# Loading the first self-attention stacks in two halves, and moving the second-chunk query/key projections into the first maximum sweep

A Trainium2 kernel in raw Bass, reviewed for correctness before it was run.

## The reference

~~~python
import numpy as np
import jax
import jax.numpy as jnp
def _softmax(x, axis=-1):
    return jax.nn.softmax(x, axis=axis)
def _gelu(x):
    return jax.nn.gelu(x, approximate=True)
def _silu(x):
    return jax.nn.silu(x)
def _sigmoid(x):
    return jax.nn.sigmoid(x)
def _layernorm(x, axis=-1, eps=1e-05):
    m = jnp.mean(x, axis=axis, keepdims=True)
    v = jnp.var(x, axis=axis, keepdims=True)
    return (x - m) / jnp.sqrt(v + eps)
def _scatter_add(tgt, idx, src, axis=0):
    return tgt.at[idx].add(src)
def _segment_sum(src, seg, n):
    return jax.ops.segment_sum(src, seg, n)
kernel_name = 'mk_decoder_preln_d1_seqx_r4_629cdf'
def setup_inputs(seed: int=0):
    np.random.seed(seed)
    _w = jnp.asarray
    def _rec_inputs():
        import jax
        import jax.numpy as jnp
        _rk = jax.random.key(seed)
        x = 7.22e-05 + 1 * jax.random.normal(jax.random.fold_in(_rk, 1), (1, 2048, 256), jnp.float32)
        _lenS = 2048 - jax.random.randint(jax.random.fold_in(_rk, 7), (1,), 0, max(1, 2048 // 4) + 1, jnp.int32)
        _lenS2 = 1601 - jax.random.randint(jax.random.fold_in(_rk, 8), (1,), 0, max(1, 1601 // 4) + 1, jnp.int32)
        _ctx_1024P = jax.random.normal(jax.random.fold_in(_rk, 11), (1, 16, 256), jnp.float32)
        _ctx_1024c = jax.random.dirichlet(jax.random.fold_in(_rk, 511), 0.3 * jnp.ones((16,), jnp.float32), (1, 1601))
        _ctx_1024t = jnp.einsum('bsk,bkd->bsd', _ctx_1024c, _ctx_1024P)
        _ctx_1024t = _ctx_1024t * jax.lax.rsqrt(jnp.mean(jnp.square(_ctx_1024t)) + 1e-12) * 0.953939
        ctx_1024 = 4.13588e-05 + 0.999923 * (_ctx_1024t + 0.3 * jax.random.normal(jax.random.fold_in(_rk, 611), (1, 1601, 256), jnp.float32))
        return (x, ctx_1024)
    x, ctx_1024 = _rec_inputs()
    def _L0_attn_setup():
        import jax, jax.numpy as jnp
        import numpy as np
        B, T, D_MODEL, N_HEADS = (2, 512, 256, 16)
        key = jax.random.key(seed)
        ks = jax.random.split(key, 5)
        w_scale = 0.02
        return {'x': jax.random.normal(ks[0], (B, T, D_MODEL), jnp.float32), 'Wq': jax.random.normal(ks[1], (D_MODEL, D_MODEL), jnp.float32) * w_scale, 'Wk': jax.random.normal(ks[2], (D_MODEL, D_MODEL), jnp.float32) * w_scale, 'Wv': jax.random.normal(ks[3], (D_MODEL, D_MODEL), jnp.float32) * w_scale, 'Wo': jax.random.normal(ks[4], (D_MODEL, D_MODEL), jnp.float32) * w_scale}
    _L0_attn_all = _L0_attn_setup()
    _L0_attn_in = {k: v for k, v in _L0_attn_all.items() if k in ('Wq', 'Wk', 'Wv', 'Wo')}
    del _L0_attn_all
    def _L0_xattn_setup():
        import jax, jax.numpy as jnp
        import numpy as np
        N_HEAD, MODEL_DIM, KEY_DIM, VALUE_DIM = (16, 256, 64, 64)
        B, S = (4, 512)
        EPS = 1e-05
        TEMP = float(np.sqrt(KEY_DIM))
        key = jax.random.key(seed)
        ks = jax.random.split(key, 12)
        d = {'query': jax.random.normal(ks[0], (B, S, MODEL_DIM), jnp.float32), 'key': jax.random.normal(ks[1], (B, S, MODEL_DIM), jnp.float32), 'value': jax.random.normal(ks[2], (B, S, MODEL_DIM), jnp.float32), 'Wq': jax.random.normal(ks[3], (MODEL_DIM, N_HEAD * KEY_DIM), jnp.float32) * np.sqrt(2.0 / (MODEL_DIM + KEY_DIM)), 'bq': jnp.zeros((N_HEAD * KEY_DIM,), jnp.float32), 'Wk': jax.random.normal(ks[4], (MODEL_DIM, N_HEAD * KEY_DIM), jnp.float32) * np.sqrt(2.0 / (MODEL_DIM + KEY_DIM)), 'bk': jnp.zeros((N_HEAD * KEY_DIM,), jnp.float32), 'Wv': jax.random.normal(ks[5], (MODEL_DIM, N_HEAD * VALUE_DIM), jnp.float32) * np.sqrt(2.0 / (MODEL_DIM + VALUE_DIM)), 'bv': jnp.zeros((N_HEAD * VALUE_DIM,), jnp.float32), 'Wo': jax.random.normal(ks[6], (N_HEAD * VALUE_DIM, MODEL_DIM), jnp.float32) * np.sqrt(2.0 / (N_HEAD * VALUE_DIM + MODEL_DIM)), 'bo': jnp.zeros((MODEL_DIM,), jnp.float32), 'ln_gamma': jnp.ones((MODEL_DIM,), jnp.float32), 'ln_beta': jnp.zeros((MODEL_DIM,), jnp.float32)}
        return d
    _L0_xattn_all = _L0_xattn_setup()
    _L0_xattn_in = {k: v for k, v in _L0_xattn_all.items() if k in ('Wq', 'bq', 'Wk', 'bk', 'Wv', 'bv', 'Wo', 'bo', 'ln_gamma', 'ln_beta')}
    del _L0_xattn_all
    def _L0_ffn_setup():
        import jax, jax.numpy as jnp
        import numpy as np
        FEATURES = 256
        D_IN = 256
        def fp8_gemm_optimized(x, input_scale, kernel, kernel_scale):
            s_in = input_scale[0]
            s_k = kernel_scale[0]
            x_q = (x.astype(jnp.float32) / s_in).astype(jnp.float8_e4m3fn)
            k_q = (kernel.astype(jnp.float32) / s_k).astype(jnp.float8_e4m3fn)
            y = jnp.dot(x_q.astype(jnp.float32), k_q.astype(jnp.float32), preferred_element_type=jnp.float32)
            return y * (s_in * s_k)
        key = jax.random.key(seed)
        kx, kk, kb = jax.random.split(key, 3)
        x = jax.random.normal(kx, (4, 2048, D_IN), dtype=jnp.float32)
        limit = np.sqrt(6.0 / (D_IN + FEATURES)).astype(np.float32)
        kernel = jax.random.uniform(kk, (D_IN, FEATURES), dtype=jnp.float32, minval=-limit, maxval=limit).astype(jnp.bfloat16)
        input_scale = jnp.ones((1,), dtype=jnp.float32)
        kernel_scale = jnp.ones((1,), dtype=jnp.float32)
        bias = jnp.zeros((FEATURES,), dtype=jnp.bfloat16)
        return {'x': x, 'kernel': kernel, 'input_scale': input_scale, 'kernel_scale': kernel_scale, 'bias': bias}
    _L0_ffn_all = _L0_ffn_setup()
    _L0_ffn_in = {k: v for k, v in _L0_ffn_all.items() if k in ('kernel', 'input_scale', 'kernel_scale', 'bias')}
    del _L0_ffn_all
    return {'x': x, 'ctx_1024': ctx_1024, 'L0_attn_Wq': _L0_attn_in['Wq'], 'L0_attn_Wk': _L0_attn_in['Wk'], 'L0_attn_Wv': _L0_attn_in['Wv'], 'L0_attn_Wo': _L0_attn_in['Wo'], 'L0_xattn_Wq': _L0_xattn_in['Wq'], 'L0_xattn_bq': _L0_xattn_in['bq'], 'L0_xattn_Wk': _L0_xattn_in['Wk'], 'L0_xattn_bk': _L0_xattn_in['bk'], 'L0_xattn_Wv': _L0_xattn_in['Wv'], 'L0_xattn_bv': _L0_xattn_in['bv'], 'L0_xattn_Wo': _L0_xattn_in['Wo'], 'L0_xattn_bo': _L0_xattn_in['bo'], 'L0_xattn_ln_gamma': _L0_xattn_in['ln_gamma'], 'L0_xattn_ln_beta': _L0_xattn_in['ln_beta'], 'L0_ffn_kernel': _L0_ffn_in['kernel'], 'L0_ffn_input_scale': _L0_ffn_in['input_scale'], 'L0_ffn_kernel_scale': _L0_ffn_in['kernel_scale'], 'L0_ffn_bias': _L0_ffn_in['bias']}
def reference(x, ctx_1024, L0_attn_Wq, L0_attn_Wk, L0_attn_Wv, L0_attn_Wo, L0_xattn_Wq, L0_xattn_bq, L0_xattn_Wk, L0_xattn_bk, L0_xattn_Wv, L0_xattn_bv, L0_xattn_Wo, L0_xattn_bo, L0_xattn_ln_gamma, L0_xattn_ln_beta, L0_ffn_kernel, L0_ffn_input_scale, L0_ffn_kernel_scale, L0_ffn_bias):
    import jax
    import jax.numpy as jnp
    def _L0_attn_ref(x, Wq, Wk, Wv, Wo):
        import jax, jax.numpy as jnp
        import numpy as np
        B, T, D_MODEL, N_HEADS = (2, 512, 256, 16)
        Bv, Tv, _ = x.shape
        H = N_HEADS
        D = D_MODEL // H
        q = (x @ Wq.T).reshape(Bv, Tv, H, D).transpose(0, 2, 1, 3)
        k = (x @ Wk.T).reshape(Bv, Tv, H, D).transpose(0, 2, 1, 3)
        v = (x @ Wv.T).reshape(Bv, Tv, H, D).transpose(0, 2, 1, 3)
        scale = jnp.sqrt(jnp.asarray(D, jnp.float32))
        scores = jnp.einsum('bhqd,bhkd->bhqk', q, k) / scale
        slopes = jnp.asarray([2.0 ** (-8.0 * h / H) for h in range(1, H + 1)], jnp.float32)
        pos = jnp.arange(Tv)
        dist = jnp.abs(pos[None, :] - pos[:, None]).astype(jnp.float32)
        bias = -dist[None, :, :] * slopes[:, None, None]
        causal_mask = jnp.triu(jnp.ones((Tv, Tv), dtype=bool), 1)
        bias = jnp.where(causal_mask[None, :, :], -jnp.inf, bias)
        scores = scores + bias[None]
        attn = jax.nn.softmax(scores, axis=-1)
        out = jnp.einsum('bhqk,bhkd->bhqd', attn, v)
        out = out.transpose(0, 2, 1, 3).reshape(Bv, Tv, D_MODEL)
        return out @ Wo.T
    def _L0_xattn_ref(query, key, value, Wq, bq, Wk, bk, Wv, bv, Wo, bo, ln_gamma, ln_beta):
        import jax, jax.numpy as jnp
        import numpy as np
        N_HEAD, MODEL_DIM, KEY_DIM, VALUE_DIM = (16, 256, 64, 64)
        B, S = (4, 512)
        EPS = 1e-05
        TEMP = float(np.sqrt(KEY_DIM))
        b, sq, _ = query.shape
        residual = query
        q = (query @ Wq + bq).reshape(b, sq, N_HEAD, KEY_DIM)
        k = (key @ Wk + bk).reshape(b, key.shape[1], N_HEAD, KEY_DIM)
        v = (value @ Wv + bv).reshape(b, value.shape[1], N_HEAD, VALUE_DIM)
        scores = jnp.einsum('bqhd,bkhd->bhqk', q, k) / TEMP
        attn = jax.nn.softmax(scores, axis=-1)
        out = jnp.einsum('bhqk,bkhd->bqhd', attn, v).reshape(b, sq, N_HEAD * VALUE_DIM)
        out = out @ Wo + bo + residual
        mu = jnp.mean(out, axis=-1, keepdims=True)
        var = jnp.var(out, axis=-1, keepdims=True)
        return (out - mu) * jax.lax.rsqrt(var + EPS) * ln_gamma + ln_beta
    def _L0_ffn_ref(x, kernel, input_scale, kernel_scale, bias):
        import jax, jax.numpy as jnp
        import numpy as np
        FEATURES = 256
        D_IN = 256
        def fp8_gemm_optimized(x, input_scale, kernel, kernel_scale):
            s_in = input_scale[0]
            s_k = kernel_scale[0]
            x_q = (x.astype(jnp.float32) / s_in).astype(jnp.float8_e4m3fn)
            k_q = (kernel.astype(jnp.float32) / s_k).astype(jnp.float8_e4m3fn)
            y = jnp.dot(x_q.astype(jnp.float32), k_q.astype(jnp.float32), preferred_element_type=jnp.float32)
            return y * (s_in * s_k)
        dtype = jnp.bfloat16
        x = x.astype(dtype)
        orig_shape = x.shape
        x2 = x.reshape(-1, x.shape[-1])
        y = fp8_gemm_optimized(x2, input_scale, kernel, kernel_scale)
        y = y.astype(dtype) + bias
        return y.reshape(orig_shape[:-1] + (FEATURES,))
    x = x + _L0_attn_ref(_layernorm(x, axis=-1), L0_attn_Wq, L0_attn_Wk, L0_attn_Wv, L0_attn_Wo)
    x = x + _L0_xattn_ref(_layernorm(x, axis=-1), ctx_1024, ctx_1024, L0_xattn_Wq, L0_xattn_bq, L0_xattn_Wk, L0_xattn_bk, L0_xattn_Wv, L0_xattn_bv, L0_xattn_Wo, L0_xattn_bo, L0_xattn_ln_gamma, L0_xattn_ln_beta)
    x = x + _L0_ffn_ref(_layernorm(x, axis=-1), L0_ffn_kernel, L0_ffn_input_scale, L0_ffn_kernel_scale, L0_ffn_bias)
    return x
_drawn_inputs = setup_inputs
def setup_inputs(seed=0):
    import zlib
    import numpy as np
    out = dict(_drawn_inputs(seed))
    spreads = {'L0_xattn_bq': (0.0, 0.295),
     'L0_xattn_bk': (0.0, 0.8),
     'L0_xattn_bv': (0.0, 0.1),
     'L0_xattn_bo': (0.0, 0.1),
     'L0_xattn_ln_gamma': (1.0, 0.2),
     'L0_xattn_ln_beta': (0.0, 0.1),
     'L0_ffn_bias': (0.0, 0.1)}
    factors = {'L0_attn_Wq': 8.0, 'L0_attn_Wk': 8.0}
    for name, (base, spread) in spreads.items():
        noise = np.random.default_rng([zlib.crc32(name.encode()), seed]).standard_normal(out[name].shape)
        drawn = base * np.exp(spread * noise) if base else spread * noise
        out[name] = jnp.asarray(drawn.astype(out[name].dtype))
    for name, factor in factors.items():
        out[name] = (out[name] * factor).astype(out[name].dtype)
    return out
~~~

## The kernel before

This version passed the check below.

Parts that the change does not touch are left out, as marked.

~~~python
from collections import namedtuple
from contextlib import ExitStack
import numpy as np
import concourse.bass as bass
from concourse import mybir
F32, F32R = mybir.dt.float32, mybir.dt.float32r
BF16, F16, I32 = mybir.dt.bfloat16, mybir.dt.float16, mybir.dt.int32
ALU, ACT, AX = mybir.AluOpType, mybir.ActivationFunctionType, mybir.AxisListType
P = 128
T, D, S = 2048, 256, 1601
NT = T // P
DC = D // P
H = 16
DH1, DH2 = D // H, 64
NS, NFULL = -(-S // P), S // P
SE = S + S % 2
BQ = 512
NB, TB = T // BQ, BQ // P
LN_EPS = 1e-5
ROWS_LAG = 3
FOLD_LAG, TURN_LAG, OUT_LAG = 2, 2, 2
SUMS_LAG, PROJECT_LAG, LAST_PROJECT_LAG = 4, TB + 7, TB + 3
SELF_RING = 7
CROSS_RING, NSCORES = 3, 4
NW, NP_WEIGHTS = 5, 11
TAIL_AT, TAIL_APART = (1, 4, 7, 10, 13, 15, 17), 3
MASKED = -1.0e30
# ... lines 28 to 30 left out
HP = 2
NP = H // HP
HT = TB // 2
HALF = P // HP
SLOPES, SHIFT, OWN, USED = 0, 1, 3, 3 + 3 * DH1
VW, COL = DH1 + 1, 32
NSTACK = 3
KEY_ROWS = 3 * H
SELF_SCALE, CROSS_SCALE = 1.0 / DH1 ** 0.5, 1.0 / DH2 ** 0.5
QUARTER = (SE // 4) // 2 * 2
CROSS_CHUNKS = [(k0, min(SE, k0 + QUARTER) if k0 < 3 * QUARTER else SE, min(S, k0 + QUARTER) if k0 < 3 * QUARTER else S)
                for k0 in range(0, 4 * QUARTER, QUARTER)]
KEY_BLOCKS = [(k0, min(S, k0 + BQ)) for k0 in range(0, S, BQ)]
NK = len(KEY_BLOCKS)
APART = NSCORES // HP * P
VALUE_TILES = [(t0, min(NS, t0 + TB)) for t0 in range(0, NS, TB)]
# ... lines 47 to 79 left out
class Order:
    def __init__(self):
        self.stages, self.banks, self.soon, self.step = [], 0, [], 0
        self.pending, self.batch = [], []
        self.build()
    def put(self, kind, *at, banks=0):
        self.stages.append(Stage(kind, at, self.banks))
        self.banks += banks
# ... lines 88 to 95 left out
    def sweep1(self, p, blocks=range(NB), waits=False):
# ... lines 97 to 105 left out
        last = [(0, what) for _, what in made]
        return steps + (last if waits else [(0, lambda: self.after(ROWS_LAG, last[-1][1]))])
    def values(self):
        for _ in range(2):
# ... lines 110 to 145 left out
    def pair_sweep1(self, p, blocks=range(NB), waits=False):
# ... lines 147 to 155 left out
        last = [(0, what) for _, what in made]
        return steps + (last if waits else [(0, lambda: self.after(ROWS_LAG, last[-1][1]))])
    def pair_values(self):
        for _ in range(len(self.pending) or 1):
# ... lines 160 to 241 left out
    def mingled(self, steps, others):
        every = len(steps) // (len(others) + 1)
        merged = []
        for n, step in enumerate(steps):
            merged.append(step)
            if n % every == every - 1 and n // every < len(others):
                merged.append(others[n // every])
        return merged
    def overlap_first(self, main, sides):
        for b, side in enumerate(sides):
            self.interleave([m for m in main if m[2] == b], side, start=0.0, end=0.9)
    def build(self):
        put = self.put
        def turn(b):
            for c in range(DC):
                put("turn", b, c, banks=1)
        put("x_load", 0), put("x_load", 1), put("weights_load")
        for b in range(2, NB):
            put("x_load", b)
        put("fill", 0), put("fill", 1)
        put("norm", 0), turn(0)
        for b in range(NB):
            if b + 1 < NB:
                put("norm", b + 1)
            for name in "qk":
                put("queries_keys", b, name, 0, banks=1)
            if b + 1 < NB:
                turn(b + 1)
        put("stacks", 0), put("stacks", 1)
        for b in range(NB):
            for name in "qk":
                for c in range(1, DC):
                    put("queries_keys", b, name, c, banks=1)
        value_steps = [(1, lambda b=b, half=half: put("self_values", b, half, banks=1)) for b in range(NB)
                       for half in range(2)]
        early, late = range(NB // 2), range(NB // 2, NB)
        self.interleave([(w, step, 0) for w, step in self.sweep1(0, early, waits=True)], value_steps, start=0.0)
        first = self.sweep2(0)
        self.interleave([m for m in first if m[2] in early], self.sweep1(0, late, waits=True), start=0.0)
        put("fill", 2), put("stacks", 2)
        for p in range(NP):
            if 0 < p < NP - 2:
                put("stacks", p + 2)
            if p == NP - NSTACK:
                put("cross_load")
            if p == 0:
                self.interleave([m for m in first if m[2] in late], self.sweep1(1), start=0.0, end=0.95)
            elif p < NP - 1:
                context = []
                if p == NP - 2:
                    context = [(1, lambda b=b, c=c: put("context_turn", b, c, banks=1))
                               for b in range(-(-S // BQ)) for c in range(DC)]
                main = self.sweep2(p)
                self.spread(main, self.mingled(self.sweep1(p + 1), context), [n for n in range(len(main)) if n % 3 < 2])
            else:
                self.interleave(self.sweep2(p), [])
        while self.pending or self.soon:
            self.values()
        def now(steps):
# ... lines 301 to 363 left out
def _decoder(nc, ctx, A, out):
    def sb(name, shape, dt, stack=ctx):
        return stack.enter_context(nc.sbuf_tensor(name, shape, dt))
    def sem(name):
        return ctx.enter_context(nc.semaphore(name))
# ... lines 369 to 376 left out
    rows_no = {a: n for n, a in enumerate(rows_at)}
    negate_no = {(s.kind, *s.at): n for n, s in enumerate(s for s in stages if s.kind in ("negate", "pair_negate"))}
    scores_at = [s.at for s in stages if s.kind == "scores"]
    scores_use = [s.use for s in stages if s.kind == "scores"]
    pair_scores_at = [s.at for s in stages if s.kind == "pair_scores"]
    parts_no = {s.at: n for n, s in enumerate(s for s in stages if s.kind == "queries_keys")}
    finish_no = {s.at: n for n, s in enumerate(s for s in stages if s.kind == "finish")}
    pair_finishes = [s.at for s in stages if s.kind == "pair_finish"]
    pair_finish_no = {a: n for n, a in enumerate(pair_finishes)}
    step_of = {a[:3]: a[3] for a in scores_at}
    pair_step_of = {a[:3]: a[3] for a in pair_scores_at}
    steps_done = {a[:3]: n + 1 for n, a in enumerate(s.at for s in stages if s.kind == "pair_values")}
    SELF_STEPS = len(scores_at)
    def last_step(p, b):
        return step_of[p, b, TB * b + TB - 1]
    def pair_last(p, b=NB - 1):
        return HP * (pair_step_of[p, b, NS - 1] + 1)
    def on_vector(p):
        return p == NP - 1
    consts_set = sem("consts_set")
    x_in = [sem(f"x_in{i}") for i in range(2)]
    w_self_in, alibi_in, masks_in, small_in = (sem(n) for n in ("w_self_in", "alibi_in", "masks_in", "small_in"))
    bo2_in, ctx_in, tails_in = sem("bo2_in"), sem("ctx_in"), sem("tails_in")
    w_pair_in = [sem(f"w_pair_in{i}") for i in range(2)]
    wo_pair_in = [sem(f"wo_pair_in{i}") for i in range(2)]
    stack_in = [sem(f"stack_in{i}") for i in range(NSTACK)]
    shift_in = [[sem(f"shift_in{i}_{b}") for b in range(NB)] for i in range(NSTACK)]
    middle_out = [sem(f"middle_out{i}") for i in range(2)]
    stored = [sem(f"stored{i}") for i in range(2)]
    values_done = sem("values_done")
    shift_ready = sem("shift_ready")
    raw_made, recip_made = sem("raw_made"), sem("recip_made")
    stats_ready, rstd_ready, normed = sem("stats_ready"), sem("rstd_ready"), sem("normed")
    parts_hi = sem("parts_hi")
    q_hi_made, keys_split = sem("q_hi_made"), sem("keys_split")
    keys_copied, apart_made = sem("keys_copied"), sem("apart_made")
    pair_scored, pair_exp, pair_values_done = sem("pair_scored"), sem("pair_exp"), sem("pair_values_done")
    added_on_vector, added_on_pool = sem("added_on_vector"), sem("added_on_pool")
    evicted, inverted, divided = sem("evicted"), sem("inverted"), sem("divided")
    pair_shift_in = [sem(f"pair_shift_in{b}") for b in range(NB)]
    shifts_cleared, one_in, one_made = (sem(n) for n in ("shifts_cleared", "one_in", "one_made"))
    bank_full = [sem(f"bank_full{i}") for i in range(SELF_RING + CROSS_RING)]
    bank_free = [sem(f"bank_free{i}") for i in range(SELF_RING + CROSS_RING)]
    resid_biased = sem("resid_biased")
    beta_added, x_bf_made, x_scaled = sem("beta_added"), sem("x_bf_made"), sem("x_scaled")
    x_rounded, row_scale_made = sem("x_rounded"), sem("row_scale_made")
    y_scaled, y_biased, y_added = sem("y_scaled"), sem("y_biased"), sem("y_added")
    inverse_made, w8_scaled, w8_made = sem("inverse_made"), sem("w8_scaled"), sem("w8_made")
# ... lines 425 to 432 left out
    CROSS_USE = next(s.use for s in stages if s.kind == "cross_start")
# ... lines 434 to 441 left out
    def bank_filled(use):
        at, count = place(use)
        return bank_full[at], count
    def bank_read(use):
        at, count = place(use)
        return bank_free[at], count
# ... lines 448 to 473 left out
    psum = ctx.enter_context(nc.psum_tensor("psum", [P, 8, BQ], F32))
# ... lines 475 to 516 left out
    middle = nc.dram_tensor("x_middle", (T, D), F32, kind="Internal").ap()
# ... lines 518 to 523 left out
    scales, inv_scales = norm_room.take([2], F32), norm_room.take([2], F32)
    out_scale = norm_room.take([1], F32)
    row_top, row_spare, row_scale = ([norm_room.take([HT], F32) for _ in range(2)] for _ in range(3))
    quant_y, quant_m = ([context[:, HT * i:HT * i + HT, :].rearrange("p t d -> p (t d)") for i in n]
                        for n in ((0, 1), (2, 3)))
    def k_high(p):
        return k_later if p else k_first
    def apart(b):
        k0, k1 = KEY_BLOCKS[b]
        return max(k0, APART), k1
    def bank_of(use):
        return bank[place(use)[0]]
    def block(b):
        return slice(b * BQ, (b + 1) * BQ)
    def tiles(b):
        return slice(TB * b, TB * b + TB)
    def block_rows(dram, b):
        return dram[block(b), :].rearrange("(t p) d -> p t d", p=P)
    def by_chunk(dram):
        return dram.rearrange("(c p) n -> p c n", p=P)
    def stacks_landed(p):
        return stack_in[p % NSTACK], 16 * (2 + 14 * (p // NSTACK + 1))
    def shift_landed(kind, p, b):
        if kind == "rows":
            return shift_in[p % NSTACK][b], 32 * (p // NSTACK + 1)
        return pair_shift_landed(p, b)
    def pair_shift_landed(p, b):
        return pair_shift_in[b], 32 * (p + 1)
    ALL_CONSTS = 7
    X_NORM = 2
    def pieces_done(b, i):
        return 2 * b + i + 1
    TAIL_POOL = 2 * (NB - 1)
    y_biased_dve, y_added_dve = sem("y_biased_dve"), sem("y_added_dve")
    def y_done(on_pool_, on_dve, b, i):
        return (on_pool_, pieces_done(b, i)) if b < NB - 1 else (on_dve, i + 1)
    def add(waiting, engine, p, b, j, s, m):
        n_block, kw, u = pair_finish_no[p, b], min(P, S - j * P), HP * s + m
        sum_ = added[n_block % 2][:, m, :]
        waiting.wait_ge(pair_exp, u + 1)
        if j == 1:
            if n_block >= 2:
                waiting.wait_ge(*bank_filled(use_of[("pair_sums", *pair_finishes[n_block - 2])]))
            old = weights[(u - HP) % NP_WEIGHTS]
        else:
            waiting.wait_ge(*added_with(p, b, j - 1, m))
            old = sum_
        engine.tensor_tensor(sum_[:kw, :], old[:kw, :], weights[u % NP_WEIGHTS][:kw, :], ALU.add) \
            .then_inc(added_with(p, b, j, m)[0], 1)
    def tensor_program(engine):
        pe = Waiting(engine)
        def take_bank(use):
            if before(use) is not None:
                pe.wait_ge(*bank_read(before(use)))
            return bank_of(use)
        def filled(use, last):
# ... lines 580 to 592 left out
        for kind, at, use in stages:
            if kind == "turn":
                b, c = at
                pe.wait_ge(normed, b + 1)
                transposes(use, x_norm[b % X_NORM], c)
            elif kind == "queries_keys":
                b, name, c = at
                w = wq1 if name == "q" else wk1
                pe.wait_ge(w_self_in, 16 * 5)
                for kc in range(DC):
                    pe.wait_ge(*bank_read(use_of["turn", b, kc]))
                project(use, lambda kc: w[:, kc, c * P:(c + 1) * P], lambda kc: norm_t[:, kc, block(b)], BQ)
            elif kind == "self_values":
                b, half = at
                slot = take_bank(use)
                for t in range(HT):
                    i = TB * b + HT * half + t
                    for kc in range(DC):
                        last = engine.matmul(slot[:, t * D:(t + 1) * D], norm_t[:, kc, i * P:(i + 1) * P],
                                             wv1[:, kc, :], start=kc == 0, stop=kc == DC - 1)
                filled(use, last)
            elif kind == "chunk":
                p, i, ch = at
                k0, k1 = self_chunks(i)[ch]
                masked_too = k1 == (i + 1) * P
                pe.wait_ge(*stacks_landed(p))
                pe.wait_ge(masks_in, 16 * 3)
                slots = [take_bank(use + m) for m in range(HP)]
                for m in range(HP):
                    r = slice(m * HALF, m * HALF + USED)
                    last = engine.matmul(slots[m][:, 0:k1 - k0], q_stack[p % NSTACK][r, i * P:(i + 1) * P],
                                         k_stack[p % NSTACK][r, k0:k1], start=True, stop=not masked_too)
                    if not masked_too:
                        filled(use + m, last)
                if masked_too:
                    for half in range(2):
                        for m in range(HP):
                            r = slice(m * HALF, (m + 1) * HALF)
                            last = engine.matmul(slots[m][:, k1 - k0 - P:k1 - k0], halves[r, half, :],
                                                 mask_rows[r, half, :], start=False, stop=half == 1)
                            if half:
                                filled(use + m, last)
            elif kind in ("rows", "pair_rows"):
                p, b = at
                slot = take_bank(use)
                pe.wait_ge(shift_ready, negate_no["negate" if kind == "rows" else "pair_negate", p, b] + 1)
                filled(use, engine.transpose(slot[0:HP * TB, 0:P], shift[:, p % 2, b, :], ident[:, :]))
            elif kind == "scores":
# ... lines 641 to 660 left out
            elif kind == "values":
                p, b, j0, s0 = at
                for n in range(2):
                    pe.wait_ge(*bank_read(use_of["self_values", (j0 + n) // TB, (j0 + n) % TB // HT]))
                pe.wait_ge(consts_set, ALL_CONSTS + 2)
                pe.wait_ge(*weights_made(s0 + 1))
# ... lines 667 to 686 left out
            elif kind == "self_turn":
                b, c = at
                pe.wait_ge(*bank_read(use_of["fold", NP - 1, b]))
                transposes(use, o_self[:, tiles(b), :], c)
            elif kind == "self_project":
                b, half = at
                for c in range(DC):
                    pe.wait_ge(*bank_read(use_of["self_turn", b, c]))
                slot = take_bank(use)
                for t in range(HT):
# ... lines 697 to 705 left out
            elif kind == "cross_start":
                for n in range(1, SELF_RING + 1):
                    pe.wait_ge(*bank_read(CROSS_USE - n))
                pe.wait_ge(raw_made, len(finish_no))
            elif kind == "resid_turn":
# ... lines 711 to 717 left out
            elif kind in ("project_keys", "project_queries"):
                p, b = at
                pe.wait_ge(w_pair_in[p % 2], 16 * 4 * (p // 2 + 1))
                if kind == "project_keys":
                    k0, k1 = KEY_BLOCKS[b]
                    for c in range(DC):
                        pe.wait_ge(*bank_read(use_of["context_turn", NB - 1, c]))
                    project(use, lambda kc: wk2[p % 2][:, kc, :], lambda kc: ctx_t[:, kc, k0:k1], k1 - k0)
                else:
                    for c in range(DC):
                        pe.wait_ge(*bank_read(use_of["resid_turn", b, c]))
                    project(use, lambda kc: wq2[p % 2][:, kc, :], lambda kc: norm_t[:, kc, block(b)], BQ)
            elif kind == "value_tiles":
# ... lines 731 to 740 left out
            elif kind == "pair_chunk":
                p, i, ch = at
                k0, k1, _ = CROSS_CHUNKS[ch]
                pe.wait_ge(*bank_read(use_of["project_queries", p, i // TB]))
                for n in range(NK):
                    pe.wait_ge(*bank_read(use_of["project_keys", p, n]))
                pe.wait_ge(shifts_cleared, 1)
                for n in range(HP):
# ... lines 749 to 775 left out
            elif kind == "pair_values":
                p, b, j, s = at
                kw, n_block = min(P, S - j * P), pair_finish_no[p, b]
                pe.wait_ge(*bank_read(use_of["value_tiles", p, j // TB]))
                if j == 0 and n_block:
                    pe.wait_ge(evicted, n_block)
# ... lines 782 to 819 left out
            elif kind == "tail_product":
                b, i = at
                slot = take_bank(use)
                pe.wait_ge(*bank_read(use_of["tail_turn", b, i]))
                pe.wait_ge(w8_made, 1)
                for n in range(HT):
# ... lines 826 to 829 left out
    def scalar_program(engine):
        act = Waiting(engine)
        def turned(use, dst, rows=BQ):
            act.wait_ge(*bank_filled(use))
            engine.copy(dst, bank_of(use)[:, 0:rows]).then_inc(emptied(use), 1)
        for kind, at, use in stages:
            if kind == "turn":
                b, c = at
                turned(use, norm_t[:, c, block(b)])
            elif kind == "queries_keys":
                b, name, c = at
                act.wait_ge(*bank_filled(use))
                engine.copy(part[name, "hi"][:, c, block(b)], bank_of(use)).then_inc(parts_hi, 1)
            elif kind == "self_values":
                b, half = at
# ... lines 845 to 891 left out
            elif kind in ("project_keys", "project_queries"):
# ... lines 893 to 901 left out
                if kind == "project_keys":
# ... lines 903 to 905 left out
                    if p >= 2:
                        act.wait_ge(*bank_filled(use_of["pair_chunk", p - 1, NT - 1, len(CROSS_CHUNKS) - 1] + HP - 1))
                    targets = [(k_whole[:, k0:k1], k1 - k0)] + [(k0_hi[p % 2], APART)] * (b == 0) \
                        + [(k_high(p)[:, k0:k1], k1 - k0)]
# ... lines 910 to 915 left out
            elif kind == "key_rests":
                p, b = at
                k0, k1 = apart(b)
                act.wait_ge(*bank_read(use_of["project_keys", p, b]))
                engine.copy(dk_hi[p % 2][:, k0 - APART:k1 - APART], dk_whole[:, k0 - APART:k1 - APART]) \
                    .then_inc(apart_made, 1)
# ... lines 922 to 977 left out
    def vector_program(engine):
# ... lines 979 to 982 left out
        def statistics(first_tile, n_tiles, rows):
# ... lines 984 to 988 left out
            last.then_inc(stats_ready, 1)
        def normalise(call, dst, rows, b):
            dve.wait_ge(rstd_ready, call + 1)
            for t in range(TB):
# ... lines 993 to 995 left out
            last.then_inc(normed, 1)
        def quantise(i, dst):
            y, m = quant_y[i], quant_m[i]
            chain.on(engine.tensor_scalar(m.bitcast(I32), y.bitcast(I32), 0x7F800000, None, ALU.bitwise_and))
# ... lines 1000 to 1004 left out
            return engine.tensor_tensor(dst, y, m, ALU.subtract)
        def not_a_number_past_448(dst, src, spare):
            chain.on(engine.tensor_scalar(spare, src, FP8_MAX, -FP8_MAX, ALU.min, ALU.max))
            after_last()
# ... lines 1009 to 1012 left out
        for kind, at, use in stages:
# ... lines 1014 to 1021 left out
            elif kind == "queries_keys":
                b, name, c = at
                dve.wait_ge(parts_hi, parts_no[at] + 1)
                engine.tensor_tensor(part[name, "lo"][:, c, block(b)], bank_of(use),
                                     part[name, "hi"][:, c, block(b)].bitcast(F32), ALU.subtract) \
# ... lines 1027 to 1037 left out
            elif kind in ("negate", "pair_negate"):
                p, b = at
                for n in range(HP):
                    dve.wait_ge(*bank_read(newest_max - n))
                rows, was = ("rows" if kind == "negate" else "pair_rows"), p - 2
                if kind == "pair_negate" and p < 2:
# ... lines 1044 to 1049 left out
            elif kind == "fold":
# ... lines 1051 to 1053 left out
                dve.wait_ge(*bank_filled(use))
                engine.reciprocal(recip[:, n % 2, :, :], o[:, :, :, DH1]).then_inc(recip_made, 1)
                for half in range(2):
                    dve.wait_ge(*bank_filled(use_of["self_values", NB - 1, half]))
# ... lines 1058 to 1069 left out
            elif kind == "self_norm":
                b, = at
                for half in range(2):
                    dve.wait_ge(*bank_read(use_of["self_project", b, half]))
                statistics(TB * b, TB, lambda t: x_blocks[b % 2][:, t, :])
                dve.wait_ge(*scores_made(last_step(NP - NSTACK, NB - 1)))
                normalise(stats_of["self_norm", b], resid[:, tiles(b), :], x_blocks[b % 2], b)
            elif kind == "cross_start":
# ... lines 1078 to 1099 left out
            elif kind == "value_tiles":
# ... lines 1101 to 1106 left out
                elif p == 1:
                    dve.wait_ge(values_done, SELF_STEPS)
                    dve.wait_ge(*bank_filled(use_of["pair_chunk", 0, NT - 1, len(CROSS_CHUNKS) - 1] + HP - 1))
                dve.wait_ge(w_pair_in[p % 2], 16 * 4 * (p // 2 + 1))
                for kw, ta, tb in ((P, t0, min(t1, NFULL)), (S - NFULL * P, NFULL, t1)):
# ... lines 1112 to 1121 left out
            elif kind == "pair_invert":
                p, b, t = at
                cols = slice(t * P, (t + 1) * P)
                dve.wait_ge(*bank_read(use_of["pair_sums", p, b]))
                engine.reciprocal(pair_recip[:, cols], pair_recip[:, cols]).then_inc(inverted, 1)
            elif kind == "pair_project":
                p, b = at
                dve.wait_ge(resid_biased, b + 1)
                for half in range(2):
                    rows = resid[:, TB * b + HT * half:TB * b + HT * half + HT, :]
                    if p:
                        dve.wait_ge(*bank_read(use_of["pair_project", p - 1, b] + half))
                    dve.wait_ge(*bank_filled(use + half))
                    engine.tensor_tensor(rows, bank_of(use + half).rearrange("p (t d) -> p t d", t=HT), rows, ALU.add) \
# ... lines 1136 to 1148 left out
            elif kind == "tail_statistics":
                b, i = at
                dve.wait_ge(*bank_read(use_of["pair_project", NP - 1, b] + i))
                statistics(TB * b + HT * i, HT, lambda t: resid[:, TB * b + HT * i + t, :])
            elif kind == "tail_add_norm":
# ... lines 1154 to 1179 left out
            elif kind == "tail_rounded":
# ... lines 1181 to 1188 left out
                if b:
                    dve.wait_ge(*bank_read(use_of["tail_product", b - 1, i]))
                not_a_number_past_448(row_scale[i], row_top[i], row_spare[i])
                engine.tensor_scalar(row_scale[i], row_scale[i], out_scale, None, ALU.add) \
                    .then_inc(row_scale_made, 1)
            elif kind == "tail_product" and at[0] == NB - 1:
                b, i = at
                dve.wait_ge(*bank_read(use))
                engine.tensor_tensor(y_bf[i], y_bf[i], bias8.unsqueeze(1).broadcast_to([P, HT, D]), ALU.add) \
                    .then_inc(y_biased_dve, 1)
# ... lines 1199 to 1203 left out
    def pool_program(engine):
# ... lines 1205 to 1221 left out
        for kind, at, use in stages:
# ... lines 1223 to 1266 left out
            elif kind == "pair_divide":
                n_block = pair_finish_no[at]
                pool.wait_ge(evicted, n_block + 1)
                pool.wait_ge(inverted, TB * (n_block + 1))
                engine.tensor_tensor(o_pair[n_block % 2], o_pair[n_block % 2], pair_recip, ALU.mult) \
                    .then_inc(divided, 1)
            elif kind == "tail_product" and at[0] < NB - 1:
                b, i = at
                pool.wait_ge(*bank_read(use))
                engine.tensor_tensor(y_bf[i], y_bf[i], bias8.unsqueeze(1).broadcast_to([P, HT, D]), ALU.add) \
                    .then_inc(y_biased, 1)
            elif kind == "tail_store" and at[0] < NB - 1:
                b, i = at
                xr = x_blocks[b % 2][:, HT * i:HT * i + HT, :]
                pool.wait_ge(y_biased, pieces_done(b, i))
                engine.tensor_tensor(xr, xr, y_bf[i], ALU.add).then_inc(y_added, 1)
    def sync_program(engine):
        sp = Waiting(engine)
        def load_pair(p):
            i, cols = p % 2, slice(p * P, (p + 1) * P)
            for w, name in ((wq2, "wq2"), (wk2, "wk2"), (wv2, "wv2")):
                engine.dma_start(w[i], by_chunk(A[name][:, cols])).then_inc(w_pair_in[i], 16)
            engine.dma_start(bv2[i], A["bv2"][cols].partition_broadcast(P)).then_inc(w_pair_in[i], 16)
        def load_out(p):
            engine.dma_start(wo2[p % 2], A["wo2"][p * P:(p + 1) * P, :]).then_inc(wo_pair_in[p % 2], 16)
        for kind, at, use in stages:
            if kind == "x_load":
                b, = at
                if b >= 2:
                    sp.wait_ge(normed, b - 1)
                engine.dma_start(x_blocks[b % 2][:, :, :], block_rows(A["x"][0], b)).then_inc(x_in[b % 2], 16)
            elif kind == "weights_load":
                for w, name in ((wq1, "wq1"), (wk1, "wk1"), (wv1, "wv1"), (wo1, "wo1")):
                    engine.dma_start(w[:, :, :], by_chunk(A[name])).then_inc(w_self_in, 16)
                engine.dma_start(fold[:, :], A["fold"]).then_inc(w_self_in, 16)
                for n, table in enumerate((halves, mask_rows, mask_cols)):
                    engine.dma_start(table[:, :, :], A["masks"][n]).then_inc(masks_in, 16)
                engine.dma_start(alibi[:, :], A["alibi"]).then_inc(alibi_in, 16)
            elif kind == "fill":
                i, = at
                sp.wait_ge(alibi_in, 16)
                if i == NSTACK - 1:
                    for b in range(NB):
                        for half in range(2):
                            sp.wait_ge(*bank_filled(use_of["self_values", b, half]))
                for m in range(HP):
                    r = m * HALF
                    engine.dma_start(k_stack[i][r:r + OWN, :].bitcast(F32), alibi[KEY_ROWS:KEY_ROWS + OWN, :]) \
                        .then_inc(stack_in[i], 16)
            elif kind == "stacks":
                p, = at
                i = p % NSTACK
                for name in "qk":
                    for c in range(p * HP * DH1 // P + 1):
                        sp.wait_ge(parts_hi, parts_no[NB - 1, name, c] + 1)
                        sp.wait_ge(*bank_read(use_of["queries_keys", NB - 1, name, c]))
                if p >= NSTACK:
                    sp.wait_ge(*scores_made(last_step(p - NSTACK, NB - 1)))
                for m in range(HP):
                    h = HP * p + m
                    c, r0 = divmod(h * DH1, P)
                    for name, parts, dst in (("q", ("hi", "hi", "lo"), q_stack[i]), ("k", ("hi", "lo", "hi"), k_stack[i])):
                        for n, which in enumerate(parts):
                            r = m * HALF + OWN + n * DH1
                            engine.dma_start(dst[r:r + DH1, :].bitcast(F32),
                                             part[name, which][r0:r0 + DH1, c, :].bitcast(F32)) \
                                .then_inc(stack_in[i], 16)
                    engine.dma_start(q_stack[i][m * HALF:m * HALF + OWN, :].bitcast(F32), alibi[OWN * h:OWN * (h + 1), :]) \
                        .then_inc(stack_in[i], 16)
            elif kind == "rows":
                p, b = at
                landed, _ = shift_landed("rows", p, b)
                src = shift_rows[rows_no["rows", p, b] % 2]
                sp.wait_ge(*bank_read(use))
                for m in range(HP):
                    r = m * HALF + SHIFT
                    engine.dma_start(q_stack[p % NSTACK][r:r + 1, block(b)].bitcast(F32)
                                     .rearrange("a (t p) -> a t p", p=P),
                                     src[m * TB:(m + 1) * TB, :].bitcast(F32)).then_inc(landed, 16)
            elif kind == "pair_rows":
                p, b = at
                sp.wait_ge(*bank_read(use))
                sp.wait_ge(shifts_cleared, 1)
                if p:
                    sp.wait_ge(pair_scored, pair_last(p - 1, b))
                src = shift_rows[rows_no["pair_rows", p, b] % 2]
                for n in range(HP):
                    r = n * DH2
                    engine.dma_start(shifts[r:r + 1, b, :].bitcast(F32).rearrange("a (t p) -> a t p", p=P),
                                     src[n * TB:(n + 1) * TB, :].bitcast(F32)).then_inc(pair_shift_in[b], 16)
            elif kind == "cross_load":
                for p in range(NP - NSTACK, NP):
                    sp.wait_ge(*stacks_landed(p))
                engine.dma_start(context[:, 0:NFULL, :],
                                 A["ctx"][0, 0:NFULL * P, :].rearrange("(t p) d -> p t d", p=P)).then_inc(ctx_in, 16)
                engine.dma_start(context[0:S - NFULL * P, NFULL, :], A["ctx"][0, NFULL * P:S, :]).then_inc(ctx_in, 16)
                load_pair(0), load_pair(1), load_out(0), load_out(1)
                for dst, name in ((bq2, "bq2"), (bk2, "bk2")):
                    engine.dma_start(dst, A[name]).then_inc(small_in, 16)
                engine.dma_start(bo2, A["bo2"].partition_broadcast(P)).then_inc(bo2_in, 16)
                engine.dma_start(o_pair[0][:, 0:P], A["one_row"]).then_inc(one_in, 16)
            elif kind == "self_load":
                b, = at
                sp.wait_ge(normed, 2 + b + 1)
                if b >= 2:
                    sp.wait_ge(middle_out[b % 2], 16)
                engine.dma_start(x_blocks[b % 2][:, :, :], block_rows(A["x"][0], b)).then_inc(x_in[b % 2], 16)
            elif kind == "self_project" and at[1]:
                b, _ = at
                for half in range(2):
                    sp.wait_ge(*bank_read(use_of["self_project", b, half]))
                engine.dma_start(block_rows(middle, b), x_blocks[b % 2][:, :, :]).then_inc(middle_out[b % 2], 16)
            elif kind == "pair_load":
                p, = at
                sp.wait_ge(*bank_filled(use_of["project_keys", p - 2, NK - 1]))
                sp.wait_ge(*bank_filled(use_of["project_queries", p - 2, NB - 1]))
                for n in range(len(VALUE_TILES)):
                    sp.wait_ge(*bank_read(use_of["value_tiles", p - 2, n]))
                load_pair(p)
            elif kind == "pair_out_load":
                p, = at
                sp.wait_ge(*bank_filled(use_of["pair_project", p - 2, NB - 1] + 1))
                load_out(p)
            elif kind == "tail_weights_load":
                for b in range(NB):
                    sp.wait_ge(*bank_filled(use_of["project_queries", NP - 1, b]))
                for dst, name in ((gamma, "gamma"), (beta, "beta"), (bias8, "bias8"), (scales[:, 0:1], "s_in"),
                                  (scales[:, 1:2], "s_w")):
                    engine.dma_start(dst, A[name].partition_broadcast(P)).then_inc(tails_in, 16)
                engine.dma_start(w8_raw, by_chunk(A["w8"])).then_inc(tails_in, 16)
            elif kind == "tail_load":
                b, = at
                for i in range(2):
                    sp.wait_ge(middle_out[i], 32)
                sp.wait_ge(normed, 2 * NB)
                if b >= 2:
                    sp.wait_ge(stored[b % 2], 32)
                engine.dma_start(x_blocks[b % 2][:, :, :], block_rows(middle, b)).then_inc(x_in[b % 2], 16)
            elif kind == "tail_store":
                b, i = at
                rows = out[0][b * BQ + i * HT * P:b * BQ + (i + 1) * HT * P, :]
                sp.wait_ge(*y_done(y_added, y_added_dve, b, i))
                engine.dma_start(rows.rearrange("(t p) d -> p t d", p=P), x_blocks[b % 2][:, HT * i:HT * i + HT, :]) \
                    .then_inc(stored[b % 2], 16)
        for s in stored:
            sp.wait_ge(s, 16 * 2 * 2)
    block_ = ctx.enter_context(nc.Block())
    @block_.tensor
# ... lines 1415 to 1428 left out
def kernel(x, ctx_1024, L0_attn_Wq, L0_attn_Wk, L0_attn_Wv, L0_attn_Wo, L0_xattn_Wq, L0_xattn_bq,
# ... lines 1430 to 1448 left out
    ins = {n[:-5]: nc.dram_tensor(n, a.shape, mybir.dt.from_np(a.dtype), kind="ExternalInput").ap()
           for n, a in arrays.items()}
    out = nc.dram_tensor("out_dram", (1, T, D), F32, kind="ExternalOutput").ap()
# ... lines 1452 to 1454 left out
~~~

## The change

The first self-attention pair should start before all of its queries and keys exist. Causal tiles 0 to 7 need only the first 1024 columns, so a new `stacks_early` stage copies those columns once blocks 0 and 1 are projected, and `stacks` 0 copies the rest later. The `queries_keys` projections for chunk 1, which only pairs 4 to 7 read, move into `value_steps` to fill gaps in the first sweep over the early blocks. A semaphore of its own, `stack_early_in`, tells TensorE when the early half has landed.

~~~diff
--- before.py
+++ after.py
@@ -266,17 +266,18 @@
             for name in "qk":
                 put("queries_keys", b, name, 0, banks=1)
             if b + 1 < NB:
                 turn(b + 1)
-        put("stacks", 0), put("stacks", 1)
-        for b in range(NB):
-            for name in "qk":
-                for c in range(1, DC):
-                    put("queries_keys", b, name, c, banks=1)
-        value_steps = [(1, lambda b=b, half=half: put("self_values", b, half, banks=1)) for b in range(NB)
+            if b == NB // 2 - 1:
+                put("stacks_early")
+        put("stacks", 0)
+        value_steps = [(1, lambda b=b, name=name, c=c: put("queries_keys", b, name, c, banks=1)) for b in range(NB)
+                       for name in "qk" for c in range(1, DC)]
+        value_steps += [(1, lambda b=b, half=half: put("self_values", b, half, banks=1)) for b in range(NB)
                        for half in range(2)]
         early, late = range(NB // 2), range(NB // 2, NB)
         self.interleave([(w, step, 0) for w, step in self.sweep1(0, early, waits=True)], value_steps, start=0.0)
+        put("stacks", 1)
         first = self.sweep2(0)
         self.interleave([m for m in first if m[2] in early], self.sweep1(0, late, waits=True), start=0.0)
         put("fill", 2), put("stacks", 2)
         for p in range(NP):
@@ -399,8 +400,9 @@
     bo2_in, ctx_in, tails_in = sem("bo2_in"), sem("ctx_in"), sem("tails_in")
     w_pair_in = [sem(f"w_pair_in{i}") for i in range(2)]
     wo_pair_in = [sem(f"wo_pair_in{i}") for i in range(2)]
     stack_in = [sem(f"stack_in{i}") for i in range(NSTACK)]
+    stack_early_in = sem("stack_early_in")
     shift_in = [[sem(f"shift_in{i}_{b}") for b in range(NB)] for i in range(NSTACK)]
     middle_out = [sem(f"middle_out{i}") for i in range(2)]
     stored = [sem(f"stored{i}") for i in range(2)]
     values_done = sem("values_done")
@@ -541,9 +543,9 @@
         return dram[block(b), :].rearrange("(t p) d -> p t d", p=P)
     def by_chunk(dram):
         return dram.rearrange("(c p) n -> p c n", p=P)
     def stacks_landed(p):
-        return stack_in[p % NSTACK], 16 * (2 + 14 * (p // NSTACK + 1))
+        return stack_in[p % NSTACK], 16 * (2 + 14 * (p // NSTACK + 1) - 2 * (p % NSTACK == 0))
     def shift_landed(kind, p, b):
         if kind == "rows":
             return shift_in[p % NSTACK][b], 32 * (p // NSTACK + 1)
         return pair_shift_landed(p, b)
@@ -614,9 +616,13 @@
             elif kind == "chunk":
                 p, i, ch = at
                 k0, k1 = self_chunks(i)[ch]
                 masked_too = k1 == (i + 1) * P
-                pe.wait_ge(*stacks_landed(p))
+                if p == 0 and i < NT // 2:
+                    pe.wait_ge(stack_in[0], 16 * 2)
+                    pe.wait_ge(stack_early_in, 16 * 14)
+                else:
+                    pe.wait_ge(*stacks_landed(p))
                 pe.wait_ge(masks_in, 16 * 3)
                 slots = [take_bank(use + m) for m in range(HP)]
                 for m in range(HP):
                     r = slice(m * HALF, m * HALF + USED)
@@ -1286,8 +1292,16 @@
             i, cols = p % 2, slice(p * P, (p + 1) * P)
             for w, name in ((wq2, "wq2"), (wk2, "wk2"), (wv2, "wv2")):
                 engine.dma_start(w[i], by_chunk(A[name][:, cols])).then_inc(w_pair_in[i], 16)
             engine.dma_start(bv2[i], A["bv2"][cols].partition_broadcast(P)).then_inc(w_pair_in[i], 16)
+        def copy_parts(p, cols, landed):
+            for m in range(HP):
+                c, r0 = divmod((HP * p + m) * DH1, P)
+                for name, parts, dst in (("q", ("hi", "hi", "lo"), q_stack), ("k", ("hi", "lo", "hi"), k_stack)):
+                    for n, which in enumerate(parts):
+                        r = m * HALF + OWN + n * DH1
+                        engine.dma_start(dst[p % NSTACK][r:r + DH1, cols].bitcast(F32),
+                                         part[name, which][r0:r0 + DH1, c, cols].bitcast(F32)).then_inc(landed, 16)
         def load_out(p):
             engine.dma_start(wo2[p % 2], A["wo2"][p * P:(p + 1) * P, :]).then_inc(wo_pair_in[p % 2], 16)
         for kind, at, use in stages:
             if kind == "x_load":
@@ -1312,8 +1326,16 @@
                 for m in range(HP):
                     r = m * HALF
                     engine.dma_start(k_stack[i][r:r + OWN, :].bitcast(F32), alibi[KEY_ROWS:KEY_ROWS + OWN, :]) \
                         .then_inc(stack_in[i], 16)
+            elif kind == "stacks_early":
+                for name in "qk":
+                    sp.wait_ge(parts_hi, parts_no[NB // 2 - 1, name, 0] + 1)
+                    sp.wait_ge(*bank_read(use_of["queries_keys", NB // 2 - 1, name, 0]))
+                copy_parts(0, slice(0, T // 2), stack_early_in)
+                for m in range(HP):
+                    engine.dma_start(q_stack[0][m * HALF:m * HALF + OWN, :].bitcast(F32),
+                                     alibi[OWN * m:OWN * (m + 1), :]).then_inc(stack_early_in, 16)
             elif kind == "stacks":
                 p, = at
                 i = p % NSTACK
                 for name in "qk":
@@ -1321,17 +1343,11 @@
                         sp.wait_ge(parts_hi, parts_no[NB - 1, name, c] + 1)
                         sp.wait_ge(*bank_read(use_of["queries_keys", NB - 1, name, c]))
                 if p >= NSTACK:
                     sp.wait_ge(*scores_made(last_step(p - NSTACK, NB - 1)))
-                for m in range(HP):
+                copy_parts(p, slice(0 if p else T // 2, T), stack_in[i])
+                for m in range(HP if p else 0):
                     h = HP * p + m
-                    c, r0 = divmod(h * DH1, P)
-                    for name, parts, dst in (("q", ("hi", "hi", "lo"), q_stack[i]), ("k", ("hi", "lo", "hi"), k_stack[i])):
-                        for n, which in enumerate(parts):
-                            r = m * HALF + OWN + n * DH1
-                            engine.dma_start(dst[r:r + DH1, :].bitcast(F32),
-                                             part[name, which][r0:r0 + DH1, c, :].bitcast(F32)) \
-                                .then_inc(stack_in[i], 16)
                     engine.dma_start(q_stack[i][m * HALF:m * HALF + OWN, :].bitcast(F32), alibi[OWN * h:OWN * (h + 1), :]) \
                         .then_inc(stack_in[i], 16)
             elif kind == "rows":
                 p, b = at
~~~

## The check

The check is the build for the chip, then a run in the instruction-level simulator with its race detector on. The run must end, and the outputs must be finite and agree with the reference within bounds. The ways it can end:

A. it passes
B. a data race: two accesses to the same memory (SBUF, PSUM or DRAM) that nothing orders, a PSUM bank conflict among them
C. a semaphore race: a wait that different increments can meet, or an increment or clear that is not ordered with a wait and can change what the wait sees
D. deadlock or hang: instructions wait on each other for ever, whether the build finds the cycle, the simulator stops, or the run times out
E. NaN or inf turns up in an output or on the way
F. wrong values: finite, but they differ from the reference by more than the check allows
G. a read of memory that was never written or still holds another tile's data, or an access out of bounds
H. the build refuses the kernel: no space, an operand or instruction that the hardware rules do not allow, or a check of the builder such as low-precision accumulation
I. the chip stops the program with an error

## The review, before the run

**Counts on `stack_in`.** `fill` 0 adds 2 DMAs and `stacks` 0 now adds 12, because its `range(HP if p else 0)` loop is empty. `stacks` 3 and 6 add 14 each.
- The required totals are 14, 28 and 42 DMAs. The new `stacks_landed` gives 2+14-2, 2+28-2 and 2+42-2, which match.
- Ring 1 keeps 16, 30 and 44, and ring 2 keeps 16 and 30. `stack_early_in` receives 12+2=14, and the wait is `16 * 14`.

**Meaning of the early wait.** The early `chunk` now does `pe.wait_ge(stack_in[0], 16 * 2)`, meant as "both `fill` 0 DMAs have landed". Those DMAs write rows 0 to 2 and 64 to 66 of `k_stack[0]`, which the chunk matmul reads.
- The same semaphore also receives 12 × 16 from `copy_parts(p, slice(0 if p else T // 2, T), stack_in[i])` of `stacks` 0.
- SP issues those twelve after waiting only for `parts_hi` and the bank release of `queries_keys` NB-1, chunk 0. TensorE filled those banks before it reached any chunk, so this does not put the copies after TensorE's wait.
- Nothing in the shown code makes SP wait for `fill` 0 before issuing them. The `fill` branch waits for `alibi_in` before its own DMAs, never for `stack_in` after them.
- Up to 14 DMAs can therefore feed the semaphore while TensorE waits for 32. One fill plus one copy, or two copies, or partial engine counts can meet it.

The Trainium skill's DMA page says completion is not FIFO per issuing engine. It also says that two in-flight DMAs sharing a semaphore let a later one's early increments satisfy the earlier one's wait.

The old code took no such intermediate count. Its waits on this semaphore asked for everything issued so far, and the next batch was held by `scores_made(last_step(p - NSTACK, NB - 1))`. The per-block `shift_in` array and the separate `stack_early_in` follow the same discipline. In practice the fills land microseconds earlier, so values would be right. A detector that reasons about order rather than timing should still object.

**Early data.** Tiles i < 8 read keys up to (i+1)·128 ≤ 1024 and queries below 1024.
- `stacks_early` waits for block 1, both names, in `parts_hi` and in the bank release. In-order ScalarE and VectorE cover block 0.
- The late copies touch columns 1024 to 2047 only, so they are disjoint from the early reads.
- Rows 3 to 50 of each half are covered by three 16-row parts. Rows 0 to 2 of `q_stack[0]` come from the early full-width alibi DMA, where h = m for pair 0.

**Late chunks.** They wait for 14 × 16 on `stack_in[0]`. TensorE has already passed the early semaphore in program order, so the first-half columns and the alibi rows are ordered for them.

**Shift row.** The `rows` DMA rewrites row 1 of `q_stack[0]` after the chunk maxima. Those come after TensorE's `stack_early_in` wait, so the alibi write comes first.

**Moved projections.** `parts_no` is built from stage order, and ScalarE increments `parts_hi` in that order. Pairs 0 to 3 need only chunk 0, and pairs 4 to 7 wait for chunk 1 of block NB-1.
- In `value_steps` the eight projections precede the eight `self_values`. `fill` 2 and `fold`, which wait for `self_values` banks, therefore also follow the last projection read of `norm_t`.
- `stacks` 1 moves later, but its first reader is `sweep1(1)`.

**Deadlock and banks.** Each engine walks the same stage list, and the new waits name earlier stages. PSUM bank turns still go through `take_bank`. The body of `interleave` is not shown; it now places 16 side steps instead of 8.

**Build and numerics.** The slices are plain partition and column ranges with same-size bitcasts, and the arithmetic is unchanged.

The least trustworthy place is the wait for 32 on `stack_in[0]`. The remaining doubt is whether the detector treats DMAs of one queue as completing in order.

A 0.23, B 0.09, C 0.61, D 0.02, E 0.01, F 0.01, G 0.01, H 0.01, I 0.01

Forecast: C

## The result

The version failed with a semaphore race.

~~~text
SemaphoreRace: SP (I-25078) increments semaphore 114:stack_in0 from 32 to 48 and is not ordered after PE (I-210)'s wait for it >= 32, which can be met by SP (I-25052) (incremented it to 16), SP (I-25053) (incremented it to 32) and also by SP (I-25053) (incremented it to 32) and this update: on hardware the wait may pass after either.
~~~

## The repair

A later version passed the same check. Against the failing version:

~~~diff
--- before.py
+++ after.py
@@ -538,19 +538,19 @@
     def block(b):
         return slice(b * BQ, (b + 1) * BQ)
     def tiles(b):
         return slice(TB * b, TB * b + TB)
     def block_rows(dram, b):
         return dram[block(b), :].rearrange("(t p) d -> p t d", p=P)
     def by_chunk(dram):
         return dram.rearrange("(c p) n -> p c n", p=P)
     def stacks_landed(p):
-        return stack_in[p % NSTACK], 16 * (2 + 14 * (p // NSTACK + 1) - 2 * (p % NSTACK == 0))
+        return stack_in[p % NSTACK], 16 * (14 * (p // NSTACK + 1) + (2 if p % NSTACK else -2))
     def shift_landed(kind, p, b):
         if kind == "rows":
             return shift_in[p % NSTACK][b], 32 * (p // NSTACK + 1)
         return pair_shift_landed(p, b)
     def pair_shift_landed(p, b):
         return pair_shift_in[b], 32 * (p + 1)
     ALL_CONSTS = 7
     X_NORM = 2
     def pieces_done(b, i):
@@ -612,20 +612,19 @@
                     for kc in range(DC):
                         last = engine.matmul(slot[:, t * D:(t + 1) * D], norm_t[:, kc, i * P:(i + 1) * P],
                                              wv1[:, kc, :], start=kc == 0, stop=kc == DC - 1)
                 filled(use, last)
             elif kind == "chunk":
                 p, i, ch = at
                 k0, k1 = self_chunks(i)[ch]
                 masked_too = k1 == (i + 1) * P
                 if p == 0 and i < NT // 2:
-                    pe.wait_ge(stack_in[0], 16 * 2)
-                    pe.wait_ge(stack_early_in, 16 * 14)
+                    pe.wait_ge(stack_early_in, 16 * (2 + 14))
                 else:
                     pe.wait_ge(*stacks_landed(p))
                 pe.wait_ge(masks_in, 16 * 3)
                 slots = [take_bank(use + m) for m in range(HP)]
                 for m in range(HP):
                     r = slice(m * HALF, m * HALF + USED)
                     last = engine.matmul(slots[m][:, 0:k1 - k0], q_stack[p % NSTACK][r, i * P:(i + 1) * P],
                                          k_stack[p % NSTACK][r, k0:k1], start=True, stop=not masked_too)
                     if not masked_too:
@@ -1320,19 +1319,19 @@
                 i, = at
                 sp.wait_ge(alibi_in, 16)
                 if i == NSTACK - 1:
                     for b in range(NB):
                         for half in range(2):
                             sp.wait_ge(*bank_filled(use_of["self_values", b, half]))
                 for m in range(HP):
                     r = m * HALF
                     engine.dma_start(k_stack[i][r:r + OWN, :].bitcast(F32), alibi[KEY_ROWS:KEY_ROWS + OWN, :]) \
-                        .then_inc(stack_in[i], 16)
+                        .then_inc(stack_in[i] if i else stack_early_in, 16)
             elif kind == "stacks_early":
                 for name in "qk":
                     sp.wait_ge(parts_hi, parts_no[NB // 2 - 1, name, 0] + 1)
                     sp.wait_ge(*bank_read(use_of["queries_keys", NB // 2 - 1, name, 0]))
                 copy_parts(0, slice(0, T // 2), stack_early_in)
                 for m in range(HP):
                     engine.dma_start(q_stack[0][m * HALF:m * HALF + OWN, :].bitcast(F32),
                                      alibi[OWN * m:OWN * (m + 1), :]).then_inc(stack_early_in, 16)
             elif kind == "stacks":
~~~

## Which parts matter

Each of these was run through the same check:

- only the part of the repair at lines 547 to 547 (from `return stack_in[p % NSTACK], 16 * (2 + 14 * (p // NSTACK + 1) - 2 * (p`) of the failing version: failed with a semaphore race, as before
- only the part of the repair at lines 621 to 622 (from `pe.wait_ge(stack_in[0], 16 * 2)`) of the failing version: deadlocked ("DeadlockException: Deadlock detected! / simulate(): machine quiescent with 37 timeline(s) still parked — deadlock: /   core 0 I-12448: parked on SemWait { wait: SyncWait { sync_type: semaphore, id: 161, ant_name: Some("bank_full0"), wait_mode: sem_ge_imm, wait_value: Some(4), wait_reg: None }, receive_overhead_ns: 8 }")
- only the part of the repair at lines 1329 to 1329 (from `.then_inc(stack_in[i], 16)`) of the failing version: failed with a semaphore race ("SemaphoreRace: PE (I-210) waits for semaphore $114 stack_in0 >= 32, which can be met by SP (I-25078) (incremented it to 16), SP (I-25079) (incremented it to 32) and also by SP (I-25082) (incremented it to 80), SP (I-25083) (incremented it to 96): on hardware the wait may pass after either.")
- the repair without its part at lines 547 to 547 (from `return stack_in[p % NSTACK], 16 * (2 + 14 * (p // NSTACK + 1) - 2 * (p`) of the failing version: deadlocked ("DeadlockException: Deadlock detected! / simulate(): machine quiescent with 35 timeline(s) still parked — deadlock: /   core 0 I-12482: parked on SemWait { wait: SyncWait { sync_type: semaphore, id: 165, ant_name: Some("bank_full4"), wait_mode: sem_ge_imm, wait_value: Some(9), wait_reg: None }, receive_overhead_ns: 8 }")
- the repair without its part at lines 621 to 622 (from `pe.wait_ge(stack_in[0], 16 * 2)`) of the failing version: failed with a semaphore race ("SemaphoreRace: PE (I-210) waits for semaphore $114 stack_in0 >= 32, which can be met by SP (I-25078) (incremented it to 16), SP (I-25079) (incremented it to 32) and also by SP (I-25082) (incremented it to 80), SP (I-25083) (incremented it to 96): on hardware the wait may pass after either.")
- the repair without its part at lines 1329 to 1329 (from `.then_inc(stack_in[i], 16)`) of the failing version: deadlocked ("DeadlockException: Deadlock detected! / simulate(): machine quiescent with 37 timeline(s) still parked — deadlock: /   core 0 I-12448: parked on SemWait { wait: SyncWait { sync_type: semaphore, id: 161, ant_name: Some("bank_full0"), wait_mode: sem_ge_imm, wait_value: Some(4), wait_reg: None }, receive_overhead_ns: 8 }")

## Why

**The cause.** Two lines together cause the fault: `pe.wait_ge(stack_in[0], 16 * 2)` in the new early branch of `chunk`, and the `.then_inc(stack_in[i], 16)` of `fill`, which puts fill 0 on the same semaphore as the later copies of `stacks` 0. In the failing version `stack_in[0]` receives, before the batches of `stacks` 3 and 6:
- two increments of 16 from `fill` 0, taking it to 32;
- twelve from `copy_parts(p, slice(0 if p else T // 2, T), stack_in[i])` in `stacks` 0, taking it to 224.

The new wait asks for 32, a count in the middle of these 14 DMAs. It is meant to say that both fills have landed, but the semaphore cannot tell one DMA from another.

**What could have ordered them.** In SP's code, `fill` 0 comes first, then `stacks_early`, then `stacks` 0. The `stacks` 0 branch waits only for `parts_hi` and for the banks of block NB-1, chunk 0. TensorE filled those banks in `queries_keys` stages that precede every `chunk`. SP can therefore issue the late copies while TensorE has yet to pass its wait for 32. SP also does not wait for `fill` 0 to land before it issues them.

**The message.** I-25052 and I-25053 are the fills, taking the count to 16 and 32. I-25078 is the first late copy, taking it from 32 to 48. The run with only line 1329 changed confirms this: with the fills moved away, I-25078 takes `stack_in0` to 16. The tool lists two ways to meet the wait: both fills, or I-25053 with I-25078. In the second, I-25052 has not landed, although the matmul reads its rows of `k_stack[0]`.

**The repair.** All three parts are needed.
- Line 1329 sends `fill` 0 to `stack_early_in`, which then receives 2+14 = 16 DMAs, or 256.
- Lines 621 to 622 drop the wait on `stack_in[0]` and wait for `16 * (2 + 14)`, the whole total. No subset can meet it.
- Line 547 lowers the ring-0 totals to 12, 26 and 40 DMAs, because `stack_in[0]` lost two. The totals of rings 1 and 2 do not change.

**The partial runs agree.**
- Line 547 alone leaves the race.
- With lines 621 to 622 but without line 1329, whether or not line 547 is there, TensorE waits at an early chunk for 256. Only 14 DMAs ever increment that semaphore, giving 224, so it waits for ever.
- With line 1329 but without lines 621 to 622, TensorE still waits for 32, which the late copies alone can meet. The tool names pairs of them.
- Without line 547, TensorE waits at a pair-0 chunk with i ≥ 8 for 224, and `stack_in[0]` has 192. The next increments belong to `stacks` 3, later in stage order. SP holds them behind `scores_made(last_step(p - NSTACK, NB - 1))`, the last scores of pair 0, which TensorE reaches only after that chunk. Each waits for the other. The parked waits on `bank_full0` and `bank_full4` that the tool prints are not on these semaphores; they fit as downstream effects.

This is a cure. Every wait on the two semaphores in the code shown now asks for all increments issued up to the next ordered batch.

**Unrelated lines.** The moved projections, the shifted `stacks` 1 and the column split needed no change in the version that passed. The runs do not show whether the failing version's values would have been right, because the check stopped at the race.

## On a chip

The wait on `stack_in[0]` could pass early on a chip, because the Trainium skill's DMA page says in-flight DMAs sharing a semaphore can fill each other's count. Wrong data is doubtful, though. By the same page's rules, the 3-row fills should use the lowest three SDMA engines and the 16-row early copies all sixteen, and each strongly ordered increment lands after earlier writes of its engine, so the following wait for all of `stack_early_in` probably covers the fills; this is inference, not run.

## The review in hindsight

The forecast was right. The deciding step was to list every increment on `stack_in[0]`, note that "Up to 14 DMAs can therefore feed the semaphore while TensorE waits for 32", and check that SP's waits in `stacks` 0 name only events that depend on no `chunk`. The tool's alternative, one fill plus the first late copy, is one of the combinations the review named.

Its open doubt was whether the detector takes DMAs of one queue as completing in order. The message settles this: it admits I-25053 and I-25078 without I-25052.

One small weakness is "In practice the fills land microseconds earlier, so values would be right". No run shows this. A firmer argument was at hand in the next line, `pe.wait_ge(stack_early_in, 16 * 14)`, taken with the DMA page's engine-split and strongly-ordered-increment rules.

## What to carry to other kernels

When a load is split so that a consumer can start on part of it, look for a wait on a semaphore at less than the total that may be in flight. If a later DMA can increment that semaphore before the wait has passed, and its issuer did not wait for the earlier DMAs to land before issuing it, the count does not say which DMAs have landed. Give the early set its own semaphore and wait for its whole total. Moving an increment to another semaphore changes the thresholds on both, and the partial runs here raced or deadlocked when any one of the three edits was missing.
